# A change to a kernel

A Trainium2 kernel in raw Bass. Each change is traced through the code before it is run; then its result is given, and at the end why.

## The inputs

From the reference program:

~~~python
kernel_name = 'mk_conv_seq_d4_conv_nhwc384_r4_cfc780'
~~~

The reference program's inputs, by name, type and shape:

~~~text
x: float32 [16, 56, 56, 96]
L0_conv_mask_matrix: float32 [1024, 1, 49, 49]
L0_conv_norm1_scale: float32 [96]
L0_conv_norm1_bias: float32 [96]
L0_conv_qkv_w: float32 [96, 288]
L0_conv_qkv_b: float32 [288]
L0_conv_rel_bias_table: float32 [169, 12]
L0_conv_proj_w: float32 [96, 96]
L0_conv_proj_b: float32 [96]
L0_conv_norm2_scale: float32 [96]
L0_conv_norm2_bias: float32 [96]
L0_conv_mlp_w1: float32 [96, 384]
L0_conv_mlp_b1: float32 [384]
L0_conv_mlp_w2: float32 [384, 96]
L0_conv_mlp_b2: float32 [96]
L1_conv_norm1_w: float32 [96]
L1_conv_norm1_b: float32 [96]
L1_conv_qkv_w: float32 [96, 288]
L1_conv_qkv_b: float32 [288]
L1_conv_rel_bias_table: float32 [169, 12]
L1_conv_proj_w: float32 [96, 96]
L1_conv_proj_b: float32 [96]
L1_conv_norm2_w: float32 [96]
L1_conv_norm2_b: float32 [96]
L1_conv_mlp_w1: float32 [96, 384]
L1_conv_mlp_b1: float32 [384]
L1_conv_mlp_w2: float32 [384, 96]
L1_conv_mlp_b2: float32 [96]
L2_conv_norm1_w: float32 [96]
L2_conv_norm1_b: float32 [96]
L2_conv_qkv_w: float32 [288, 96]
L2_conv_qkv_b: float32 [288]
L2_conv_rel_bias_table: float32 [169, 12]
L2_conv_proj_w: float32 [96, 96]
L2_conv_proj_b: float32 [96]
L2_conv_norm2_w: float32 [96]
L2_conv_norm2_b: float32 [96]
L2_conv_fc1_w: float32 [384, 96]
L2_conv_fc1_b: float32 [384]
L2_conv_fc2_w: float32 [96, 384]
L2_conv_fc2_b: float32 [96]
L3_conv_ln1_g: float32 [96]
L3_conv_ln1_b: float32 [96]
L3_conv_qkv_w: float32 [96, 288]
L3_conv_qkv_b: float32 [288]
L3_conv_proj_w: float32 [96, 96]
L3_conv_proj_b: float32 [96]
L3_conv_rpb_table: float32 [169, 4]
L3_conv_ln2_g: float32 [96]
L3_conv_ln2_b: float32 [96]
L3_conv_fc1_w: float32 [96, 384]
L3_conv_fc1_b: float32 [384]
L3_conv_ln3_g: float32 [384]
L3_conv_ln3_b: float32 [384]
L3_conv_fc2_w: float32 [384, 96]
L3_conv_fc2_b: float32 [96]
~~~

## The kernel

This version passes the check below. Parts that the changes do not touch are left out, as marked.

~~~python
import numpy as np
import concourse.bass as bass
from concourse import mybir
from contextlib import ExitStack
F32 = mybir.dt.float32
ALU = mybir.AluOpType
ACT = mybir.ActivationFunctionType
AX = mybir.AxisListType
B, H, W, C = 16, 56, 56, 96
WS, SHIFT = 7, 3
N = WS * WS
NWR = H // WS
PAIRS_IMG = NWR * NWR // 2
ROW2 = 64
TOK = ROW2 + WS * WS
PAIR = 2 * N
IMGS = 4
GROUPS = B // IMGS
NP = IMGS * PAIRS_IMG
QUAD = 4
NQ = NP // QUAD
HID = 4 * C
HC = HID // 128
LAYERS = 4
EPS = 1e-5
HEADS = [12, 12, 12, 4]
KEYROW = 4 * N
TABLE = 2 * WS - 1
HALF = 54
GRP = 32
P = 128
# ... lines 32 to 46 left out
class Unit:
    def __init__(self, index, count, offset=0, pairs=0, pair_count=None):
        self.base, self.count, self.offset = index, count, offset
        self.pairs, self.pair_count = pairs, pair_count
        self.static = isinstance(index, int)
    def __add__(self, d):
        return Unit(self.base, self.count, self.offset + d, self.pairs, self.pair_count)
    def __sub__(self, d):
        return self + -d
    def pair(self, d):
        return Unit(self.pairs, self.pair_count, self.offset * QUAD + d)
    @property
    def index(self):
        return self.base + self.offset
    @property
    def done(self):
        return self.count + self.offset + 1
# ... lines 64 to 81 left out
def build(nc, d, x_in, out):
    ctx = ExitStack()
    with ctx:
        def sb(name, shape):
            return ctx.enter_context(nc.sbuf_tensor(name, shape, F32))
        def sem(name):
            return ctx.enter_context(nc.semaphore(name))
# ... lines 89 to 113 left out
        QT = sb("QT", [P, 2, QUAD, PAIR])
        room = sb("room", [P, 2 * QUAD * 2 * KEYROW])
        S = sb("S", [TOK, 2, 12 * N])
        mx = sb("mx", [TOK, 2, 12])
        PT = sb("PT", [PAIR, 4, 6, 2, N])
        Vd = sb("Vd", [PAIR, QUAD, 2, HALF])
        Vbd = sb("Vbd", [PAIR, 2, QUAD, 2, 2, HALF])
        rec = sb("rec", [TOK, QUAD * 12])
        Ot = sb("Ot", [TOK, QUAD, C])
        OT = sb("OT", [C + 1, QUAD, PAIR])
        xn4 = sb("xn4", [PAIR, 2, QUAD, C])
        h4 = sb("h4", [C + 1, 2, QUAD, PAIR])
        G = sb("G", [P, 2, HC, QUAD * PAIR])
# ... lines 127 to 135 left out
        ps = ctx.enter_context(nc.psum_tensor("ps", [P, 8, 512], F32))
# ... lines 137 to 145 left out
        s_fin = sem("group_finished")
        a_xn, a_t1, a_ht, a_v, a_vd, a_k, a_ke, a_q, a_qe = (sem(n) for n in (
            "xn_ready", "xnT_done", "hT_ready", "v_done", "v_dense_ready", "k_done", "k_ready", "q_done", "q_ready"))
        s_vb = [sem("v_even_spread"), sem("v_odd_spread")]
        a_mb, a_sc, a_bi, a_mx, a_sub, a_exp, a_pt, a_pte = (sem(n) for n in (
            "bias_masked", "scores_done", "biased", "max_ready", "sub_ready", "exp_ready", "PT_done", "PT_ready"))
# ... lines 152 to 155 left out
        s_ones = sem("output_pads_set")
        s_vones = sem("v_ones_set")
        s_stand = sem("waits_held")
        (x_bn, x_agg, x_mv), (a_bn, a_agg, a_mv), (m_bn, m_agg, m_mv) = (
# ... lines 160 to 178 left out
        PT_BANK = [3, 3, 3, 4]
        O_BANK, Z_BANK, X_BANK = 5, 6, 7
        XTps = ps[0:C, X_BANK, 0:QUAD * PAIR]
        Kps = ps[0:P, X_BANK, 0:QUAD * PAIR]
        Qps = ps[0:P, Z_BANK, 0:QUAD * PAIR]
        Vps = ps[0:PAIR, Z_BANK, 0:4 * C]
        OTps = ps[0:C, Z_BANK, 0:QUAD * P]
        Yps = ps[0:PAIR, Z_BANK, 0:QUAD * C]
        LAYER_WAITS = LAYERS * NP
        LAYER_QUADS = LAYERS * NQ
        RSTD_PHASES = 2 * LAYERS - 2
        def quad_steps(eng, base, body, full=4):
            skew, unroll = 2, 2
            pbase = base * QUAD if isinstance(base, int) else eng.snap(base * QUAD)
            for i in range(-skew, full):
                body(Unit(0, base, i, 0, pbase), i, lambda d: 0 <= i + d < NQ)
            with eng.Fori(full, NQ - skew - unroll + 1, unroll) as r:
                n = eng.snap(base + r)
                r4 = eng.snap(r * QUAD)
                n4 = eng.snap(pbase + r4)
                nc.disable_value_cache = False
                for j in range(unroll):
                    body(Unit(r, n, j, r4, n4), j, lambda d: True)
                nc.disable_value_cache = True
            for i in range(NQ - skew, NQ + skew + 1):
                body(Unit(0, base, i, 0, pbase), i, lambda d: 0 <= i + d < NQ)
        def qkv_at(l, j):
            wide = C if HEADS[l] == 12 else P
            return l * 3 * C + j * wide
        def values_of(t, nh, b):
            width = C // nh + 1
            return t[:, :, b * width:(b + 1) * width]
        def outputs_of(nh):
            width = 2 * (C // nh) + 2
            return ps[0:TOK, O_BANK, 0:QUAD * width * nh // 2].rearrange("p (j b n) -> p j b n", j=QUAD, n=width)
        def stand(eng):
            eng.sem_inc(s_stand, 1)
        def waits(eng):
            def wait(s, p):
                if not (p.static and p.index < 0):
                    eng.wait_ge(s, p.done)
            return wait
        def runs(first, last):
            A = NWR
# ... lines 223 to 237 left out
        def tokens(eng, g, store, s, first=0, last=IMGS, turn=0, turns=1):
            dram = out if store else x_in
            rows_of = x[:, bass.ds((g % 2) * NP, NP), :].rearrange("p (a j) c -> p a j c", j=4)
            for n, (q, a, j, row, col) in enumerate(runs(first, last)):
# ... lines 242 to 249 left out
                eng.dma_start(dst, src).then_inc(s, 16)
        def mask_quad(sp, g, q, slot):
            for w in range(2):
                src = bass.AP(d["L0_conv_mask_matrix"].tensor,
                              (g * NP + q * QUAD) * (2 * N * N) + w * N * N,
                              [[N, N], [2 * N * N, QUAD], [1, N]])
                sp.dma_start(mask0[ROW2 * w:ROW2 * w + N, slot, :, :], src).then_inc(s_mask[slot], 16)
        TOK_DMAS = len(list(runs(0, IMGS)))
        HALF_DMAS = len(list(runs(0, IMGS // 2)))
        LOADS = TOK_DMAS
        n_const = [0]
        def stage(l):
            return room[:, 12 * N * l:12 * N * l + HEADS[l] * N]
        def load_bias(eng, l, loaded):
            nh = HEADS[l]
            for r in range(WS):
                staged = stage(l)[WS * r:WS * (r + 1), :].rearrange("p (h a b) -> p h a b", h=nh, a=WS)
                for rk in range(WS):
                    src = bass.AP(d[names(l)["table"]].tensor, (r + rk) * TABLE,
                                  [[1, WS], [TABLE * TABLE, nh], [1, WS]])
                    eng.dma_start(staged[:, :, rk, :], src).then_inc(loaded, 16)
        @block.sync
        def _(sp):
            def load(dst, src):
                sp.dma_start(dst, src).then_inc(s_const, 16)
                n_const[0] += 16
            nc.disable_value_cache = True
            tokens(sp, 0, False, s_x, turn=0, turns=2)
            load(ident[:, :], d["ident"])
            load(kmask[:, :], d["kmask"])
            load(average[:, :], d["average"])
            for l in range(LAYERS):
                k = names(l)
                def row(name):
                    return d[k[name]].rearrange("(a n) -> a n", a=1)
                def col(name):
                    return d[k[name]].rearrange("(n a) -> n a", a=1)
                dh = C // HEADS[l]
                for rows, src in ((slice(0, C), d[k["wqkv"]]), (slice(C, C + 1), row("bqkv"))):
                    for j in range(2):
                        dst, part = wqkv[rows, qkv_at(l, j):qkv_at(l, j + 1)], src[:, C * j:C * (j + 1)]
                        if HEADS[l] == 4:
                            dst = dst.rearrange("c (h n) -> c h n", n=GRP)[:, :, 0:dh]
                            part = part.rearrange("c (h n) -> c h n", n=dh)
                        load(dst, part)
                    for a in range(2):
                        at = qkv_at(l, 2) + a * (C // 2)
                        load(wqkv[rows, at:at + C // 2].rearrange("c (t n) -> c t n", n=dh),
                             src[:, 2 * C:3 * C].rearrange("c (t a n) -> c t a n", a=2, n=dh)[:, :, a, :])
                load(wp[0:C, l, :], d[k["wp"]])
                load(wp[C:C + 1, l, :], row("bp"))
                load(w1[0:C, l, :], d[k["w1"]])
                load(w1[C:C + 1, l, :], row("c1"))
                load(w2[:, l, :, :], d[k["w2"]].rearrange("(c p) n -> p c n", p=P))
                load(c2[:, l, :], row("c2").to_broadcast([P, C]))
                for j, n in enumerate(("g1", "b1", "g2", "b2")):
                    load(gb[:, l, j:j + 1], col(n))
            for j, n in enumerate(("L3_conv_ln3_g", "L3_conv_ln3_b")):
                for c in range(HC):
                    load(gb3[:, j, c:c + 1], d[n][P * c:P * (c + 1)].rearrange("(n a) -> n a", a=1))
            sp.wait_ge(s_memset, 1)
            load(mask4[:, :, :].rearrange("p a b -> p (a b)"), d["mask4"])
            for q in range(2):
                mask_quad(sp, 0, q, q)
            for g in range(GROUPS):
                for l in range(LAYERS):
                    base = g * LAYER_QUADS + l * NQ
                    wait = waits(sp)
                    width = HEADS[l] // 2 * (C // HEADS[l] + 1)
                    def spread(i, j, on):
                        if on(1):
                            wait(a_vd, i + 1)
                            stand(sp)
                            wait(a_pv, i - 1)
                            stand(sp)
                            par = (j + 1) % 2
                            for w in range(2):
                                for a in range(2):
                                    sp.dma_start(Vbd[N * a:N * (a + 1), par, :, w, a, 0:width],
                                                 Vd[N * w:N * (w + 1), :, a, 0:width]).then_inc(s_vb[par], 16)
                        if l == 0 and on(0):
                            masked = g * NP + i.index * QUAD + QUAD
                            sp.wait_ge(a_mb, masked if i.static else sp.snap(masked))
                            stand(sp)
                            if on(2):
                                mask_quad(sp, g, i.index + 2, j % 2)
                            elif g + 1 < GROUPS:
                                mask_quad(sp, g + 1, i.index + 2 - NQ, j % 2)
                    quad_steps(sp, base, spread, 4)
                    if l == 0 and g > 0:
                        sp.wait_ge(s_fin, g)
                        tokens(sp, g - 1, True, s_out)
                    if l == 1 and g + 1 < GROUPS:
                        if g > 0:
                            sp.wait_ge(s_out, g * (16 * TOK_DMAS))
                        tokens(sp, g + 1, False, s_x)
                    if l == 2:
                        if g + 1 < GROUPS:
                            sp.wait_ge(s_x, (g + 2) * (16 * LOADS))
                        sp.sem_inc(s_next, 1)
            sp.wait_ge(m_res, GROUPS * LAYER_QUADS - NQ // 2)
            stand(sp)
            tokens(sp, GROUPS - 1, True, s_out, 0, IMGS // 2)
            sp.wait_ge(s_fin, GROUPS)
            tokens(sp, GROUPS - 1, True, s_out, IMGS // 2, IMGS, turn=0, turns=2)
            sp.wait_ge(s_out, (GROUPS - 1) * (16 * TOK_DMAS) + 2 * 16 * HALF_DMAS)
            stand(sp)
        @block.gpsimd
        def _(pool):
            for t in (mask0, room, Vbd):
                pool.memset(t[:], 0.0)
            for t in (hT, OT, h4):
                pool.memset(t[:], 1.0)
            for l in range(LAYERS):
                pool.memset(bias[l][:], 0.0)
            pool.memset(wqkv[:, qkv_at(LAYERS - 1, 0):qkv_at(LAYERS - 1, 2)].rearrange("p (h n) -> p h n", n=GRP)[:, :, C // 4:GRP], 0.0)
            pool.memset(eps[:], EPS)
            pool.memset(neghalf[:], -0.5).then_inc(s_memset, 1)
            pool.wait_ge(s_memset, 1)
            for l in range(1, LAYERS):
                load_bias(pool, l, s_braw)
            pool.wait_ge(s_braw, 16 * (LAYERS - 1) * WS * WS)
            pool.wait_ge(s_braw0, 16 * WS * WS)
            for l in range(LAYERS):
                pool.dma_start(stage(l)[ROW2:ROW2 + N, :], stage(l)[0:N, :]).then_inc(s_bsec, 16)
            with pool.Fori(0, GROUPS) as g:
                xb = pool.snap((g % 2) * NP, min_val=0, max_val=NP)
                for l in range(LAYERS):
                    base = pool.snap(g * LAYER_QUADS + l * NQ)
                    mbase = base
                    def norm(k):
                        if l == 0:
                            pool.wait_ge(s_nm, g * 2 + k + 1)
                            pool.tensor_tensor(rstd[:, 0:IMGS], vpe[:, 0:IMGS], neghalf[:, 0:IMGS],
                                               ALU.pow).then_inc(s_pow, 1)
                    def token_rstd(first, phase):
                        count = (g * RSTD_PHASES + phase) * NQ
                        count = count + first.index // QUAD if first.static else pool.snap(count + first.index // QUAD)
                        four = bass.ds(first.index, QUAD)
                        pool.tensor_tensor(rstd[:, four], mv[:, four, 1], eps[:, :], ALU.add).then_inc(s_ve, 1)
                        pool.wait_ge(s_ve, count + 1)
                        stand(pool)
                        pool.tensor_tensor(rstd[:, four], rstd[:, four], neghalf[:, :], ALU.pow).then_inc(s_rstd, 1)
# ... lines 393 to 395 left out
                    def masked(quad, j, s):
                        if s == 0:
                            loaded = (g * NQ + quad.index - j % 2 + 2) * 16
                            pool.wait_ge(s_mask[j % 2], loaded if quad.static else pool.snap(loaded))
                        masks_of = mask0[:, j % 2, s, :].unsqueeze(1).to_broadcast([TOK, 12, N])
                        pool.tensor_tensor(masked_bias[:, s % 2, :, :],
                                           bias[0][0:TOK, 0, :].rearrange("p (h k) -> p h k", k=N), masks_of,
                                           ALU.add).then_inc(a_mb, 1)
                    def attend(i, j, on):
                        for s in range(QUAD):
                            if l == 0 and s < 3 and on(0):
                                masked(i, j, s + 1)
                            if l == 0 and s == 3 and on(1):
                                masked(i + 1, j + 1, 0)
                            if on(0):
                                wait(a_mx, i.pair(s))
                                v = S[:, s % 2, 0:n].rearrange("p (h k) -> p h k", k=N)
                                m = mx[:, s % 2, 0:HEADS[l]].unsqueeze(2).to_broadcast([TOK, HEADS[l], N])
                                pool.tensor_tensor(v, v, m, ALU.subtract).then_inc(a_sub, 1)
                            if s == 0 and on(-3):
                                done = i - 3
                                wait(a_agg, done)
                                stand(pool)
                                pool.tensor_copy(mv[:, bass.ds(done.index * QUAD, QUAD), :],
                                                 agg[:, (j + 1) % 2, :, :]).then_inc(a_mv, 1)
                                if l > 0:
                                    wait(a_mv, done)
                                    token_rstd(Unit(done.index * QUAD, None), 2 * l - 1)
                            if s == 1 and l > 0 and on(2):
                                ahead = i + 2
                                four = bass.ds(ahead.index * QUAD, QUAD)
                                known = (g * RSTD_PHASES + 2 * l - 2) * NQ + ahead.index + 1
                                pool.wait_ge(s_rstd, known if i.static else pool.snap(known))
                                if on(1):
                                    wait(a_t1, i + 1)
                                pool.tensor_tensor(xn[:, :, :], x[:, bass.ds(xb + ahead.index * QUAD, QUAD), :],
                                                   mv[:, four, 0:1].to_broadcast([PAIR, QUAD, C]),
                                                   ALU.subtract).then_inc(a_xc, 1)
                            if s == 2 and l > 0 and on(2):
                                wait(a_xc, i + 2)
                                pool.tensor_tensor(xn[:, :, :], xn[:, :, :],
                                                   rstd[:, bass.ds((i + 2).index * QUAD, QUAD)].unsqueeze(2)
                                                   .to_broadcast([PAIR, QUAD, C]), ALU.mult).then_inc(a_xn, 1)
                    if l == 0:
                        pool.sem_inc(a_xc, NQ)
                    quad_steps(pool, base, attend, 4)
                    norm(1)
                    mwait = waits(pool)
                    def mlp(i, j0, on):
                        s = j0 % 2
                        if on(1):
                            p = i + 1
                            mwait(m_xn, p)
                            v = x[:, bass.ds(xb + p.index * QUAD, QUAD), :]
                            b = c2[0:PAIR, l, :].unsqueeze(1).to_broadcast([PAIR, QUAD, C])
                            pool.tensor_tensor(v, v, b, ALU.add).then_inc(m_c2, 1)
                        if l < LAYERS - 1 and on(-2):
                            mwait(m_mv, i - 2)
                            token_rstd(Unit((i - 2).index * QUAD, None), 2 * l)
                        if l == LAYERS - 1 and on(0):
                            pool.wait_ge(l_vp, g * NQ + i.index + 1)
                            pool.tensor_tensor(r3[:, s, :], vp3[:, s, :], neghalf[:, 0:QUAD],
                                               ALU.pow).then_inc(l_pow, 1)
                    quad_steps(pool, mbase, mlp)
        @block.scalar
        def _(act):
            tokens(act, 0, False, s_x, turn=1, turns=2)
            act.wait_ge(s_memset, 1)
            load_bias(act, 0, s_braw0)
            act.wait_ge(s_const, n_const[0])
            with act.Fori(0, GROUPS) as g:
                xb = act.snap((g % 2) * NP, min_val=0, max_val=NP)
                for l in range(LAYERS):
                    base = act.snap(g * LAYER_QUADS + l * NQ)
                    mbase = base
                    wait = waits(act)
                    nh = HEADS[l]
                    blocks = nh // 2
                    def attend(i, j, on):
                        o = (j + 1) % 2
                        def key_slot(a):
                            return act.activation(
                                Kbd[:, o, :, :, a, :].rearrange("p j w n -> p (j w) n"),
                                Kps[0:C, :].rearrange("p (g n) -> p g n", n=N), ACT.Copy, scale=kmask[:, a:a + 1])
                        for s in range(QUAD):
                            if l == 0 and s == 0 and on(2):
                                ahead = i + 2
                                act.wait_ge(s_nmr, g + 1)
                                if not i.static:
                                    stand(act)
                                if on(1):
                                    wait(a_t1, i + 1)
                                at = bass.ds(ahead.index * QUAD, 1)
                                act.activation(xn[:, :, :], x[:, bass.ds(xb + ahead.index * QUAD, QUAD), :],
                                               ACT.Identity, bias=nmr[:, at], scale=vpe[:, at]).then_inc(a_xn, 1)
                            e = (s + 1) % 2
                            prior = i.pair(s - 1)
                            has_prior = on(-1) if s == 0 else on(0)
                            if s == 1 and on(1):
                                wait(a_k, i + 1)
                                if nh == 12:
                                    key_slot(0)
                                else:
                                    act.activation(Kfull[:, o, :, :].rearrange("p j n -> p (j n)"), Kps,
                                                   ACT.Copy).then_inc(a_ke, 1)
                            if s == 3 and nh == 12 and on(1):
                                key_slot(3).then_inc(a_ke, 1)
                            if has_prior:
                                wait(a_sub, prior)
                                act.activation(S[:, e, 0:nh * N], S[:, e, 0:nh * N], ACT.Exp).then_inc(a_exp, 1)
                            if s == 1 and on(1):
                                rows = C if nh == 12 else P
                                wait(a_q, i + 1)
                                act.activation(QT[0:rows, o, :, :].rearrange("p j n -> p (j n)"), Qps[0:rows, :], ACT.Copy,
                                               scale=float(C // nh) ** -0.5).then_inc(a_qe, 1)
                            if s in (1, 2) and nh == 12 and on(1):
                                key_slot(s)
                            if s == 3 and on(-1):
                                wait(a_ot, i - 1)
                                act.activation(OT[0:C, :, :].rearrange("p j (w n) -> p (j w) n", w=2),
                                               OTps.rearrange("p (g n) -> p g n", n=ROW2)[:, :, 0:N],
                                               ACT.Copy).then_inc(a_ote, 1)
                            if has_prior:
                                k = min(blocks, 3)
                                banks = blocks // k
                                wait(a_pt, prior)
                                act.activation(
                                    PT[:, (s + 3) % 4, 0:blocks, :, :].rearrange("p (b t) w n -> p b (t w) n", b=banks),
                                    PTps[:, PT_BANK[l] - 3:PT_BANK[l] - 3 + banks, 0:2 * k, 0:N], ACT.Copy).then_inc(a_pte, 1)
                            if s == 3 and on(2):
                                wait(a_t1, i + 2)
                                act.activation(hT[0:C, :, :, :].rearrange("p j w n -> p (j w n)"), XTps,
                                               ACT.Identity, bias=gb[:, l, 1:2],
                                               scale=gb[:, l, 0:1]).then_inc(a_ht, 1)
                    quad_steps(act, base, attend, 4)
                    mwait = waits(act)
                    lbase = g * NQ
                    def mlp(i, j0, on):
                        s = j0 % 2
                        if on(1):
                            p, t = i + 1, (s + 1) % 2
                            mwait(m_t, p)
                            mwait(m_w1, p - 2)
                            act.activation(h4[0:C, t, :, :].rearrange("p a b -> p (a b)"),
                                           ps[0:C, t, 0:QUAD * PAIR], ACT.Identity,
                                           bias=gb[:, l, 3:4], scale=gb[:, l, 2:3]).then_inc(m_h, 1)
                        if on(0):
                            mwait(m_w1, i)
                            mwait(m_w2, i - 2)
                            func = ACT.Gelu_apprx_tanh if l == 0 else ACT.Gelu
                            act.activation(G[:, s, :, :], ps[:, 2:2 + HC, 0:QUAD * PAIR], func).then_inc(m_g, 1)
                    def mlp3(i, j0, on):
                        s = j0 % 2
                        if on(1):
                            p, t = i + 1, (s + 1) % 2
                            for j in range(QUAD):
                                act.wait_ge(l_w1, (lbase + p.index) * QUAD + j + 1)
                                if j == 0 and not (p.static and p.index < 2):
                                    act.wait_ge(l_t, lbase + p.index - 1)
                                act.activation(gl[:, t, j, :], ps[0:PAIR, 1 + j % 2, 0:HID],
                                               ACT.Gelu).then_inc(l_g, 1)
                        if on(0):
                            act.wait_ge(l_t, lbase + i.index + 1)
                            mwait(m_w2, i - 2)
                            for c in range(HC):
                                last = act.activation(G[:, s, c, :], ps[:, 3 + c, 0:QUAD * PAIR], ACT.Identity,
                                                      bias=gb3[:, 1, c:c + 1], scale=gb3[:, 0, c:c + 1])
                            last.then_inc(m_g, 1)
                        if on(2):
                            p = i + 2
                            mwait(m_t, p)
                            mwait(m_w1, p - 2)
                            act.activation(h4[0:C, s, :, :].rearrange("p a b -> p (a b)"),
                                           ps[0:C, 0, 0:QUAD * PAIR], ACT.Identity,
                                           bias=gb[:, l, 3:4], scale=gb[:, l, 2:3]).then_inc(m_h, 1)
                    quad_steps(act, mbase, mlp3 if l == LAYERS - 1 else mlp)
            act.wait_ge(s_fin, GROUPS)
            tokens(act, GROUPS - 1, True, s_out, IMGS // 2, IMGS, turn=1, turns=2)
        @block.tensor
        def _(pe):
            pe.wait_ge(s_const, n_const[0])
            pe.wait_ge(s_memset, 1)
            with pe.Fori(0, GROUPS) as g:
                for l in range(LAYERS):
                    base = pe.snap(g * LAYER_QUADS + l * NQ)
                    mbase = base
                    wait = waits(pe)
                    nh = HEADS[l]
                    blocks = nh // 2
                    Ops = outputs_of(nh)
                    def busy(bank, times):
                        for _ in range(times):
                            pe.matmul(ps[:, bank, :], ident[:, :], w2[:, :, :, :].rearrange("p l c n -> p (l c n)")[:, 0:512], start=True, stop=True)
                    def norm0(k):
                        for n in range(2):
                            busy(0, 4)
                            pe.wait_ge(s_avg, g * 8 + 4 * k + 2 * n + 1)
                            pe.matmul(ps[0:PAIR, X_BANK, 0:IMGS], average[:, :], isum[:, :],
                                      start=True, stop=True).then_inc(s_avg, 1)
                    if l == 0:
                        norm0(0)
                    def attend(i, j, on):
                        t, o = j % 2, (j + 1) % 2
                        def project(dst, which):
                            at = slice(qkv_at(l, which), qkv_at(l, which + 1))
                            return pe.matmul(dst[0:at.stop - at.start, :], wqkv[:, at],
                                             hT[:, :, :, :].rearrange("p j w n -> p (j w n)"), start=True, stop=True)
                        for s in range(QUAD):
                            e = (s + 1) % 2
                            prior, before = i.pair(s - 1), i.pair(s - 2)
                            if i.static and i.index < 0:
                                busy(0, 2 if s in (0, 3) else 1)
                            if i.static and i.index == 0 and s < 2:
                                busy(4, 2)
                            if on(0):
# ... lines 611 to 625 left out
                            if on(-1) if s < 3 else on(0):
                                wait(a_pte, i.pair(s - 3))
                                p = (s + 1) % 4
                                if s == 3:
                                    wait(a_o, i - 1)
                                    spread = (g * LAYER_QUADS + l * NQ + i.index - t + 2) * 32
                                    pe.wait_ge(s_vb[t], spread if i.static else pe.snap(spread))
                                for b in range(blocks):
                                    for w in range(2):
                                        v = values_of(Vbd[:, o if s < 3 else t, p, w, :, :], nh, b)
# ... lines 636 to 651 left out
                            if s == 2 and on(1):
                                wait(a_qe, i + 1)
                                for p in range(QUAD):
                                    last = pe.matmul(Vps[:, C * p:C * (p + 1)], hT[:, p, :, :].rearrange("p w n -> p (w n)"),
                                                     wqkv[:, qkv_at(l, 2):qkv_at(l, 2) + C], start=True, stop=True)
                                last.then_inc(a_v, 1)
                            if s == 3 and on(-1):
                                wait(a_o, i - 1)
                                if on(1):
                                    wait(a_vd, i + 1)
                                for p in range(QUAD):
                                    last = pe.transpose(OTps[:, P * p:P * p + TOK], Ot[:, p, :], ident[0:TOK, 0:TOK])
# ... lines 664 to 672 left out
                            if on(-1) if s == 0 else on(0):
                                wait(a_pte, before)
                                wait(a_exp, prior)
                                for b in range(blocks):
                                    at = PTps[:, PT_BANK[l] - 3 + b // 3, 2 * (b % 3):2 * (b % 3) + 2, :]
                                    last = pe.transpose(at.rearrange("p w q -> p (w q)")[:, 0:TOK],
# ... lines 679 to 683 left out
                    mwait = waits(pe)
                    lbase = g * NQ
                    def second(p, t):
                        mwait(m_g, p)
                        mwait(m_res, p - 2)
                        for j in range(QUAD):
                            for c in range(HC):
                                last = pe.matmul(ps[0:PAIR, 6 + t, C * j:C * (j + 1)],
                                                 G[:, t, c, PAIR * j:PAIR * (j + 1)], w2[:, l, c, :],
                                                 start=(c == 0), stop=(c == HC - 1))
                        last.then_inc(m_w2, 1)
                    def first(p, t, bank):
                        mwait(m_xn, p)
                        for j in range(QUAD):
                            last = pe.transpose(ps[0:C, bank, PAIR * j:PAIR * (j + 1)], xn4[:, t, j, :], ident[0:PAIR, 0:PAIR])
                        last.then_inc(m_t, 1)
                    def mlp(i, j0, on):
                        s = j0 % 2
                        o = (s + 1) % 2
                        if i.static and i.index < 0:
                            busy(5, 3)
                        if on(1):
# ... lines 706 to 718 left out
                    def mlp3(i, j0, on):
                        s = j0 % 2
                        o = (s + 1) % 2
                        if on(1):
                            p = i + 1
                            mwait(m_h, p)
                            for j in range(QUAD):
                                k = (lbase + p.index) * QUAD + j
                                if not (p.static and p.index * QUAD + j < 2):
                                    pe.wait_ge(l_g, k - 1)
                                last = pe.matmul(ps[0:PAIR, 1 + j % 2, 0:HID], h4[:, o, j, :], w1[:, l, :],
# ... lines 730 to 747 left out
        def _(dve):
            dve.wait_ge(s_memset, 1)
            dve.wait_ge(s_const, n_const[0])
            def stats(u, half, at, n, t, bn):
                stand(dve)
                for j in range(n):
                    last = dve.bn_stats(bst[:, t, j, :], x[:, half + (at + j), :])
                last.then_inc(bn, 1)
            def aggregate(u, n, t, bn, ag):
                dve.wait_ge(bn, u.done)
                stand(dve)
                for j in range(n):
                    last = dve.bn_aggr(agg[:, t, j, :], bst[:, t, j, :])
                last.then_inc(ag, 1)
            def keep(u, at, n, t, ag, kept):
                dve.wait_ge(ag, u.done)
                dve.tensor_copy(mv[:, bass.ds(at, n), :], agg[:, t, 0:n, :]).then_inc(kept, 1)
            def all_stats(u, half, at, n, t, bn, ag, kept):
                stats(u, half, at, n, t, bn)
                aggregate(u, n, t, bn, ag)
                keep(u, at, n, t, ag, kept)
            dve.wait_ge(s_x, 16 * LOADS)
            def load_stats(i, j, on):
                if on(0):
                    stats(i, 0, i.index * QUAD, QUAD, j % 2, x_bn)
                if on(-1):
                    aggregate(i - 1, QUAD, (j + 1) % 2, x_bn, x_agg)
                    keep(i - 1, (i - 1).index * QUAD, QUAD, (j + 1) % 2, x_agg, x_mv)
# ... lines 776 to 793 left out
            with dve.Fori(0, GROUPS) as g:
                xb = dve.snap((g % 2) * NP, min_val=0, max_val=NP)
                next_xb = dve.snap(((g + 1) % 2) * NP, min_val=0, max_val=NP)
                for l in range(LAYERS):
                    base = dve.snap(g * LAYER_QUADS + l * NQ)
                    mbase = base
                    wait = waits(dve)
                    nh = HEADS[l]
                    kind = 0 if nh == 12 else 1
                    blocks = nh // 2
                    n = nh * N
                    dh = C // nh
                    def norm(k):
                        if l > 0:
                            if k:
                                dve.wait_ge(s_rstd, (g * RSTD_PHASES + 2 * l) * NQ)
                                stand(dve)
                            return
                        if k:
                            dve.wait_ge(a_mv, base + NQ)
                        else:
                            dve.wait_ge(x_mv, (g + 1) * NQ)
                        done = g * 2 + k
                        chain = g * 8 + 4 * k
                        means = mv[:, :, 0].rearrange("p (i a) -> p i a", i=IMGS)
                        dev = vpe[:, :].rearrange("p (i a) -> p i a", i=IMGS)
                        imb = imean[:, :].unsqueeze(2).to_broadcast([PAIR, IMGS, PAIRS_IMG])
                        ch = g * 12 + 6 * k
                        dve.reduce_sum(isum[:, :], means, axis=AX.X).then_inc(s_avg, 1)
                        dve.wait_ge(s_avg, chain + 2)
                        dve.tensor_copy(imean[:, :], ps[0:PAIR, X_BANK, 0:IMGS]).then_inc(s_chain, 1)
                        dve.wait_ge(s_chain, ch + 1)
                        dve.tensor_tensor(dev, means, imb, ALU.subtract).then_inc(s_chain, 1)
                        dve.wait_ge(s_chain, ch + 2)
                        dve.tensor_tensor(vpe[:, :], vpe[:, :], vpe[:, :], ALU.mult).then_inc(s_chain, 1)
                        dve.wait_ge(s_chain, ch + 3)
                        dve.tensor_tensor(vpe[:, :], vpe[:, :], mv[:, :, 1], ALU.add).then_inc(s_chain, 1)
                        dve.wait_ge(s_chain, ch + 4)
                        dve.reduce_sum(isum[:, :], dev, axis=AX.X).then_inc(s_avg, 1)
                        dve.wait_ge(s_avg, chain + 4)
                        dve.tensor_scalar(vpe[:, 0:IMGS], ps[0:PAIR, X_BANK, 0:IMGS], EPS, None, ALU.add).then_inc(s_nm, 1)
                        dve.tensor_copy(means, imb).then_inc(s_chain, 1)
                        dve.wait_ge(s_pow, done + 1)
                        dve.tensor_copy(dev, rstd[:, 0:IMGS].unsqueeze(2).to_broadcast([PAIR, IMGS, PAIRS_IMG])
                                        ).then_inc(s_chain, 1)
                        dve.wait_ge(s_chain, ch + 6)
                        if k == 0:
                            dve.scalar_tensor_tensor(nmr[:, :], mv[:, :, 0], -1.0, vpe[:, :], ALU.mult,
                                                     ALU.mult).then_inc(s_nmr, 1)
                        stand(dve)
                    scale = vpe if l == 0 else rstd
                    def normed(dst, p):
                        return dve.tensor_scalar(dst, x[:, xb + p, :], mv[:, p, 0:1], scale[:, bass.ds(p, 1)],
                                                 ALU.subtract, ALU.mult)
                    norm(0)
                    Ops = outputs_of(nh)
                    if l in (0, 3):
                        dve.memset(Vd[:, :, :, 0:blocks * (dh + 1)].rearrange("p j a (t n) -> p (j a) t n", n=dh + 1)[:, :, :, dh],
                                   1.0).then_inc(s_vones, 1)
                    dve.memset(ps[:, O_BANK, :], 1.0).then_inc(s_ones, 1)
                    dve.wait_ge(s_ones, g * LAYERS + l + 1)
                    def attend(i, j, on):
                        t, o = j % 2, (j + 1) % 2
                        dense = Vd[:, :, :, 0:blocks * (dh + 1)].rearrange("p j a (t n) -> p (j a) t n", n=dh + 1)[:, :, :, 0:dh]
                        if l > 0 and on(0):
                            low = 2 * ((i.index % NWR + 1) // NWR)
                            if not i.static:
                                low = dve.snap(low, min_val=0, max_val=2)
                        for s in range(QUAD):
                            e = s % 2
                            if on(0):
                                u = i.pair(s)
                                if l == 0:
                                    b = masked_bias[:, e, :, :].rearrange("p h k -> p (h k)")
                                    dve.wait_ge(a_mb, g * NP + u.index + 1)
                                    if not i.static:
                                        stand(dve)
                                else:
                                    b = bias[l][0:TOK, bass.ds(low, 2), :][:, s // 3, :]
                                dst = S[:, e, 0:n]
                                groups, scores = (3, Sps) if nh == 12 else (4, Sps4)
                                b, dst = (b.rearrange("p (g n) -> p g n", g=groups),
                                          dst.rearrange("p (g n) -> p g n", g=groups))
                                wait(a_sc, u)
                                dve.tensor_tensor(dst, scores, b, ALU.add).then_inc(a_bi, 1)
                                wait(a_bi, u)
                                dve.reduce_max(mx[:, e, 0:nh], S[:, e, 0:n].rearrange("p (h k) -> p h k", k=N),
                                               axis=AX.X).then_inc(a_mx, 1)
                            if s == 0 and on(-2):
                                wait(a_y, i - 2)
                                v = x[:, bass.ds(xb + (i - 2).index * QUAD, QUAD), :]
                                dve.tensor_tensor(v, Yps.rearrange("p (a c) -> p a c", c=C), v,
                                                  ALU.add).then_inc(a_res, 1)
                            if s == 2 and on(-1):
                                wait(a_pv, i - 1)
                                outs = Ops.rearrange("p j t (a n) -> p (j t a) n", a=2)
                                dve.reciprocal(rec[:, 0:QUAD * nh], outs[:, :, dh]).then_inc(a_rec, 1)
                                wait(a_rec, i - 1)
                                dve.tensor_tensor(
                                    Ot[:, :, :].rearrange("p j (h n) -> p (j h) n", n=dh), outs[:, :, 0:dh],
                                    rec[:, 0:QUAD * nh].unsqueeze(2).to_broadcast([TOK, QUAD * nh, dh]),
                                    ALU.mult).then_inc(a_o, 1)
                            if s == 2 and on(1):
                                wait(a_v, i + 1)
                                if on(0):
                                    spread = (g * LAYER_QUADS + l * NQ + i.index - j % 2 + 2) * 32
                                    dve.wait_ge(s_vb[j % 2], spread if i.static else dve.snap(spread))
                                made = Vps.rearrange("p (g t n) -> p g t n", g=2 * QUAD, n=dh)
                                dve.tensor_copy(dense, made).then_inc(a_vd, 1)
                            if s == 1 and on(-2):
                                wait(a_res, i - 2)
                                if not (i.static and i.index < 4):
                                    wait(a_mv, i - 4)
                                stats(i - 2, xb, (i - 2).index * QUAD, QUAD, t, a_bn)
                                aggregate(i - 2, QUAD, t, a_bn, a_agg)
                    quad_steps(dve, base, attend, 4)
                    norm(1)
                    mwait = waits(dve)
                    lbase = dve.snap(g * NQ)
                    last_layer = l == LAYERS - 1
                    if last_layer:
                        dve.wait_ge(s_next, g + 1)
                        stand(dve)
                    next_count = dve.snap((g + 1) * NQ)
                    def mlp(i, j0, on):
                        s = j0 % 2
                        o = (s + 1) % 2
                        if last_layer and on(0):
                            dve.wait_ge(l_pow, lbase + i.index + 1)
                            for j in range(QUAD):
                                last = dve.tensor_scalar(gl[:, s, j, :], gl[:, s, j, :], mv3[:, s, j, 0:1],
                                                         r3[:, s, j:j + 1], ALU.subtract, ALU.mult)
                            last.then_inc(l_n, 1)
                        if on(2):
                            p = i + 2
                            mwait(m_t, p - 2)
                            for j in range(QUAD):
                                last = normed(xn4[:, s, j, :], p.index * QUAD + j)
                            last.then_inc(m_xn, 1)
                        if last_layer and on(1):
                            p = i + 1
                            for j in range(QUAD):
                                dve.wait_ge(l_g, (lbase + p.index) * QUAD + j + 1)
                                last = dve.bn_stats(bst[:, o, j, :], gl[:, o, j, :])
                            last.then_inc(l_bn, 1)
                            dve.wait_ge(l_bn, lbase + p.index + 1)
                            stand(dve)
                            for j in range(QUAD):
                                last = dve.bn_aggr(mv3[:, o, j, :], bst[:, o, j, :])
                            last.then_inc(l_mv, 1)
                            dve.wait_ge(l_mv, lbase + p.index + 1)
                            dve.tensor_scalar(vp3[:, o, :], mv3[:, o, :, 1], EPS, None, ALU.add).then_inc(l_vp, 1)
                        if last_layer and on(0):
                            u = Unit(0, next_count, i.index) if i.static else Unit(
                                i.base, dve.snap(next_count + i.base), i.offset)
                            all_stats(u, next_xb, i.index * QUAD, QUAD, s, x_bn, x_agg, x_mv)
                        if on(-1):
                            p = i - 1
                            mwait(m_w2, p)
                            mwait(m_c2, p)
                            v = x[:, bass.ds(xb + p.index * QUAD, QUAD), :]
                            dve.tensor_tensor(v, ps[0:PAIR, 6 + o, 0:QUAD * C].rearrange("p (a c) -> p a c", c=C), v,
                                              ALU.add).then_inc(m_res, 1)
                            if not last_layer:
                                mwait(m_res, p)
                                all_stats(p, xb, p.index * QUAD, QUAD, o, m_bn, m_agg, m_mv)
                    quad_steps(dve, mbase, mlp)
                dve.wait_ge(m_res, (g + 1) * (LAYERS * NQ))
                for s in (m_bn, m_agg, m_mv):
                    dve.sem_inc(s, NQ)
                dve.sem_inc(s_fin, 1)
_CONST = constants()
def kernel(**inputs):
# ... lines 967 to 970 left out
    def give(name, a):
        a = np.ascontiguousarray(a)
        arrays[name + "_dram"] = a
        d[name] = nc.dram_tensor(name + "_dram", a.shape, mybir.dt.from_np(a.dtype), kind="ExternalInput").ap()
# ... lines 975 to 984 left out
    out = nc.dram_tensor("out_0_dram", (B, H, W, C), F32, kind="ExternalOutput").ap()
# ... lines 986 to 989 left out
~~~

## The check

Each version is built for the chip and then run in the instruction-level simulator with its race detector on. The run must end, and the outputs must be finite and agree with the reference within bounds. A version can fail by a data race, a semaphore race, a deadlock, NaN or inf, wrong values, a read of memory that it has not written, or a refusal by the build. The simulator fills memory that was never written with NaN and refuses most reads of bytes that still belong to an earlier tile.

## Change 1, to the kernel above

~~~diff
--- before.py
+++ after.py
@@ -477,6 +477,8 @@
                             return act.activation(
                                 Kbd[:, o, :, :, a, :].rearrange("p j w n -> p (j w) n"),
                                 Kps[0:C, :].rearrange("p (g n) -> p g n", n=N), ACT.Copy, scale=kmask[:, a:a + 1])
+                        dh = C // nh
+                        dense = Vd[:, :, :, 0:blocks * (dh + 1)].rearrange("p j a (t n) -> p (j a) t n", n=dh + 1)[:, :, :, 0:dh]
                         for s in range(QUAD):
                             if l == 0 and s == 0 and on(2):
                                 ahead = i + 2
@@ -510,6 +512,13 @@
                                                scale=float(C // nh) ** -0.5).then_inc(a_qe, 1)
                             if s in (1, 2) and nh == 12 and on(1):
                                 key_slot(s)
+                            if s == 2 and on(1):
+                                wait(a_v, i + 1)
+                                if on(0):
+                                    spread = (g * LAYER_QUADS + l * NQ + i.index - j % 2 + 2) * 32
+                                    act.wait_ge(s_vb[j % 2], spread if i.static else act.snap(spread))
+                                made = Vps.rearrange("p (g t n) -> p g t n", g=2 * QUAD, n=dh)
+                                act.activation(dense, made, ACT.Copy).then_inc(a_vd, 1)
                             if s == 3 and on(-1):
                                 wait(a_ot, i - 1)
                                 act.activation(OT[0:C, :, :].rearrange("p j (w n) -> p (j w) n", w=2),
@@ -854,7 +863,6 @@
                     dve.wait_ge(s_ones, g * LAYERS + l + 1)
                     def attend(i, j, on):
                         t, o = j % 2, (j + 1) % 2
-                        dense = Vd[:, :, :, 0:blocks * (dh + 1)].rearrange("p j a (t n) -> p (j a) t n", n=dh + 1)[:, :, :, 0:dh]
                         if l > 0 and on(0):
                             low = 2 * ((i.index % NWR + 1) // NWR)
                             if not i.static:
@@ -893,13 +901,6 @@
                                     Ot[:, :, :].rearrange("p j (h n) -> p (j h) n", n=dh), outs[:, :, 0:dh],
                                     rec[:, 0:QUAD * nh].unsqueeze(2).to_broadcast([TOK, QUAD * nh, dh]),
                                     ALU.mult).then_inc(a_o, 1)
-                            if s == 2 and on(1):
-                                wait(a_v, i + 1)
-                                if on(0):
-                                    spread = (g * LAYER_QUADS + l * NQ + i.index - j % 2 + 2) * 32
-                                    dve.wait_ge(s_vb[j % 2], spread if i.static else dve.snap(spread))
-                                made = Vps.rearrange("p (g t n) -> p g t n", g=2 * QUAD, n=dh)
-                                dve.tensor_copy(dense, made).then_inc(a_vd, 1)
                             if s == 1 and on(-2):
                                 wait(a_res, i - 2)
                                 if not (i.static and i.index < 4):
~~~

### Trace

1. The hunks in order.
 - Hunk 1: the ACT `attend` gains `dh` and `dense`, a view of `Vd` without the column at index `dh` of each block.
 - Hunk 2: the ACT `attend` at s == 2, on(1) waits for `a_v`, and for `s_vb[j % 2]` when on(0). It copies `Vps` (PSUM bank 6) to `dense` and increments `a_vd`.
 - Hunk 3: the DVE `attend` loses its `dense`.
 - Hunk 4: the DVE loses the same two waits, the copy and the `a_vd` increment.

2. Shapes and operands. For nh = 12, dh = 8, blocks = 6 and the width is 54; `dense` is [98, 8, 6, 8]. `made` splits 384 columns as 8 × 6 × 8. For nh = 4, dh = 24, blocks = 2 and the width is 50; both are [98, 8, 2, 24]. The PSUM page of the Trainium skill lets ScalarE read fp32 from PSUM, and the output is SBUF. `Copy` has no changed scale. The operands are legal.

3. Does ACT wait in a cycle? At s == 2 it waits for `a_v` of i+1. PE issues V after `wait(a_qe, i + 1)`, which ACT met at s == 1. The PT transpose that uses ACT's s == 2 exp stands after V in PE's body. The earlier PV work at s == 2 needs `a_pte` of pair s-3 = -1, already issued by ACT. Lines 611 to 625 are left out, so the score waits are not judged. The printed lines show no cycle.

4. Is the dense part of `Vd` overwritten while the spread reads it? At i = 0, j = 0 the wait is (0 - 0 + 2) * 32 = 64 on `s_vb[0]`; SP issued four DMAs of 16 at i = -1, which is 64. At i = 1 the wait is 64 on `s_vb[1]`, from SP's i = 0. In group 0, layer 0, at i = 6 the even count is 256, four even quads at 64 each. The last copy, at i = NQ-2, keeps the same wait. These waits moved with the copy and order it after the DMAs.

5. Is bank 6 released properly? PE at s == 3 has `if on(1): wait(a_vd, i + 1)` ahead of the `OTps` transposes. `a_vd` is now raised by the ACT copy itself, so the next visible PE write follows the read. Only ACT increments `a_vd` now, once per quad, so the count is unchanged.

6. Who writes the column that `dense` omits? Only `dve.memset(Vd[...][:, :, :, dh], 1.0).then_inc(s_vones, 1)` at l in (0, 3), before DVE's `attend`. The spread DMA reads `Vd[N * w:N * (w + 1), :, a, 0:width]`. At l = 0 that includes columns 8, 17, up to 53; at l = 3, columns 24 and 49. Before the change, SP's `wait(a_vd, i + 1)` met an increment from DVE, which came after that memset and after `dve.wait_ge(s_ones, ...)`. That is the edge the change removes.

7. Does another chain bring the memset before the first spread? Take g = 0, l = 0, i = -1. SP waits for `a_vd` >= 1; its `wait(a_pv, i - 1)` is for index -2, static, and skipped. `a_vd` follows `a_v`, which follows `a_qe`, then the Q projection, `a_ht`, `a_t1` and `a_xn`. The ACT `xn` activation waits for `s_nmr` >= 1. DVE raises `s_nmr` inside `norm(0)`, ahead of the `Vd` memset. DVE's own `attend` does nothing at i = -1 now, since on(0) is false. Biased scores and `a_mx`, which would carry the memset, start at i = 0. `s_vones` has no printed wait, in SP or ACT either.

8. The same test at l = 3. Pool's `xn` for quad 0 hangs on `s_rstd`, fed by `m_mv` of layer 2, which DVE raises before the memset. `norm(0)` returns at once for l > 0. Nothing printed orders the memset of columns 24 and 49 before the DMA at i = -1. The parts of PE's `attend` left out might hold a wait on DVE that acts at i = -1, but none is printed.

9. Effect by value. At l = 0 the memset is issued right after `nmr`, while the DMA stands behind an activation, transposes and projections, so ones probably land first and the numbers probably stay right. A read of unwritten bytes would need the DMA to win. The race detector still sees a DVE write and a DMA read of the same `Vd` bytes with no semaphore between them.

10. Weighing. The dense copy, its bank and its counts close by `s_vb`, `a_v` and `a_vd`. The ones column does not: its only order was DVE's program order ahead of `a_vd`, and ACT now raises that semaphore. This is met on the first spread, ahead of any value fault. The forecast is a data race on `Vd` between the DVE memset and the SP spread DMA.

Verdict before the run: it fails with a data race (chance of passing: 12 in 100).

### Result

The version failed with a data race.

~~~text
RaceCondition: Single-core race (core 0)
READ(Vd) without proper synchronization with prior op WRITE(Vd) which is DVE instruction #325, but this READ is only synchronized with DVE instructions through #324. The current op is SDMA packets on HWDGE queue of SP (qSPDynamicHW) engines 0,1,2,3,4,5,6 (#200 on engine 0).
Prior Instruction I-22533 : DVE Memset out=[dt.float32@Vd_set+8:[[432, 98], [9, 48]]] mode=Const constant=1065353216  update:S[v_ones_set]++1
Current Instruction I-256 :  SP DMACopy out=[dt.float32@Vbd_set:[[1728, 49], [216, 4], [1, 54]]] in=[dt.float32@Vd_set:[[432, 49], [108, 4], [1, 54]]] queue=qSPDynamicHW mode=Copy oob_is_err=True cce_op=AluOpType.bypass single_packet=False ant_dge_precooked=False  update:S[v_even_spread]+=16
~~~

## Trying a fix

Steps 6 to 8 found it. The prior WRITE of `Vd`, DVE instruction #325, is the memset that increments `v_ones_set`; the READ is SP's spread, synchronized only through #324. SP needs its own wait on `s_vones`, at l = 0 and l = 3.

~~~diff
--- before.py
+++ after.py
@@ -336,4 +336,7 @@
                             elif g + 1 < GROUPS:
                                 mask_quad(sp, g + 1, i.index + 2 - NQ, j % 2)
+                    if l in (0, LAYERS - 1):
+                        sp.wait_ge(s_vones, 2 * g + 1 + l // (LAYERS - 1))
+                        stand(sp)
                     quad_steps(sp, base, spread, 4)
                     if l == 0 and g > 0:
~~~

DVE raises `s_vones` twice per group, so SP waits for 2g + 1 at l = 0 and 2g + 2 at l = 3 before any spread; layers 1 and 2 inherit the order. The later increment follows the counted one in DVE order. DVE reaches each memset without that layer's spreads, so no cycle appears. Remaining risk: another order that DVE's `a_vd` carried into left-out lines, though `a_pte` still brings the output-bank memset to PE. Chance of passing: 86 in 100.

The patched version passed the check.

The patched version passes; it was not run on a chip. The wait on `s_vones` stands before the first spread of layers 0 and 3 and cures the fault. The copy stays on ACT, and no overlap is given up beyond the order that the ones column needs. The run does not test the layer 3 wait alone. The added `stand(sp)` raises `s_stand`, for which no printed line waits.

## Why change 1 failed

Before the change one increment of `a_vd` published two DVE writes, the dense copy and the ones before it.

The Trainium skill's architecture overview calls unsynced concurrent access a real hazard, so a chip is exposed too: if the memset landed late, the spread would hand PE old bytes in place of the ones.

The trace in hindsight. The forecast was right, and steps 6 and 7 decided it.

Step 6's "Only" holds within one layer: the layer 3 dense copy also writes column 8, and the layer 0 copy column 24, which is why the ones are set again at layers 0 and 3.

Step 5 is incomplete. Its `wait(a_vd, i + 1)` stands under `on(-1)`, so PE skips it for quads 0 and 1. Their bank 6 reads likely stay ordered through ACT's `a_ht`, raised after the copy at i = -1 and i = 0, but PE's wait for it is in left-out lines. The pass shows that some order exists.

Step 3 rests partly on left-out lines too; the pass shows that no wait cycle arises. The failing run did not reach the layer 3 case of step 8, which the patched version orders as well. Step 9's "ones probably land first" is a guess about timing.

To carry over. When an instruction and its semaphore increment move to another engine, list every earlier write or read of the old engine that the increment also published, such as the write of a constant column of the same buffer, and find for each what now orders the later access that conflicts with it.
